# A change to a kernel

A Trainium2 kernel in raw Bass for eight cores. Each change is traced through the code before it is run; then its result is given, and at the end why.

## The inputs

From the reference program:

~~~python
kernel_name = 'mk_sandwich_d1_jaxref_2048_10ede5'
def setup_inputs(seed: int = 0):
    np.random.seed(seed)
    _w = jnp.asarray
    def _L0_attn_setup():
        import jax, jax.numpy as jnp
        import numpy as np
        EPS = 0.0001
        NEG_BIAS = 0.01
        key = jax.random.key(seed)
        ks = jax.random.split(key, 9)
        B, L, D_MODEL, HALF = (4, 4096, 2048, 32)
        return {'u': jax.random.normal(ks[0], (B, L, D_MODEL), dtype=jnp.float32), 'Lambda_unconstrained_re': jax.random.normal(ks[1], (HALF,), dtype=jnp.float32) * 0.1 - 1.0, 'Lambda_im': jax.random.normal(ks[2], (HALF,), dtype=jnp.float32) * 3.0, 'B_re': jax.random.normal(ks[3], (HALF, D_MODEL), dtype=jnp.float32) * 0.02, 'B_im': jax.random.normal(ks[4], (HALF, D_MODEL), dtype=jnp.float32) * 0.02, 'C_re': jax.random.normal(ks[5], (D_MODEL, HALF), dtype=jnp.float32) * 0.05, 'C_im': jax.random.normal(ks[6], (D_MODEL, HALF), dtype=jnp.float32) * 0.05, 'D': jax.random.normal(ks[7], (D_MODEL,), dtype=jnp.float32) * 0.1, 'log_Delta': jax.random.uniform(ks[8], (2 * HALF,), minval=-3.0, maxval=-1.0, dtype=jnp.float32)}
    _L0_attn_in = _L0_attn_setup()
    def _L0_ffn_setup():
        import jax, jax.numpy as jnp
        import numpy as np
        DIM = 2048
        HID = 5632
        ZERO_POINT = 128.0
        def _qlinear(x, wq, scale):
            W = (wq.astype(jnp.float32) - ZERO_POINT) * scale[:, None]
            return jnp.einsum('bsd,hd->bsh', x, W)
        key = jax.random.key(seed)
        ks = jax.random.split(key, 7)
        B, S = (4, 2048)
        sg = jax.random.uniform(ks[1], (HID,)) * (0.02 / np.sqrt(DIM)) + 0.0001
        su = jax.random.uniform(ks[3], (HID,)) * (0.02 / np.sqrt(DIM)) + 0.0001
        sd = jax.random.uniform(ks[5], (DIM,)) * (0.02 / np.sqrt(HID)) + 0.0001
        return {'x': jax.random.normal(ks[0], (B, S, DIM), dtype=jnp.float32), 'wq_gate': jax.random.randint(ks[2], (HID, DIM), 0, 256, dtype=jnp.int32), 's_gate': sg, 'wq_up': jax.random.randint(ks[4], (HID, DIM), 0, 256, dtype=jnp.int32), 's_up': su, 'wq_down': jax.random.randint(ks[6], (DIM, HID), 0, 256, dtype=jnp.int32), 's_down': sd}
    _L0_ffn_in = _L0_ffn_setup()
    _d = {
        "L0_attn_u": _L0_attn_in["u"],
        "L0_attn_Lambda_unconstrained_re": _L0_attn_in["Lambda_unconstrained_re"],
        "L0_attn_Lambda_im": _L0_attn_in["Lambda_im"],
        "L0_attn_B_re": _L0_attn_in["B_re"],
        "L0_attn_B_im": _L0_attn_in["B_im"],
        "L0_attn_C_re": _L0_attn_in["C_re"],
        "L0_attn_C_im": _L0_attn_in["C_im"],
        "L0_attn_D": _L0_attn_in["D"],
        "L0_attn_log_Delta": _L0_attn_in["log_Delta"],
        "L0_ffn_wq_gate": _L0_ffn_in["wq_gate"],
        "L0_ffn_s_gate": _L0_ffn_in["s_gate"],
        "L0_ffn_wq_up": _L0_ffn_in["wq_up"],
        "L0_ffn_s_up": _L0_ffn_in["s_up"],
        "L0_ffn_wq_down": _L0_ffn_in["wq_down"],
        "L0_ffn_s_down": _L0_ffn_in["s_down"],
    }
    _x0 = _d["L0_attn_u"]
    _d["L0_attn_u"] = jax.random.normal(jax.random.fold_in(jax.random.key(seed), 1), (4, 4096, 2048), dtype=_x0.dtype)
    del _x0
    return _d
~~~

## The kernel

This version passes the check below. Parts that the changes do not touch are left out, as marked.

~~~python
import contextlib
import numpy as np
import concourse.bass as bass
import concourse.mybir as mybir
from concourse.bass_utils import run_bass_kernel_spmd
F32 = mybir.dt.float32
BF16 = mybir.dt.bfloat16
U8 = mybir.dt.uint8
I32 = mybir.dt.int32
AF = mybir.ActivationFunctionType
ALU = mybir.AluOpType
B, L, D = 4, 4096, 2048
HID = 5632
NCH = 32
T = 2048
HB = 44
PI = float(np.pi)
TWO_PI = float(2.0 * np.pi)
EPS_LN = 1e-5
KB = 1024
PASS = (256, 512, 512, 512, 256)
NP = len(PASS)
NO = tuple(n // 128 for n in PASS)
OT = tuple(sum(NO[:i]) for i in range(NP))
BLK = 256
RING = tuple(4 if n == 256 else 2 for n in PASS)
FRONT = {4: (0, 1, 2, 3, 5, 6, 9, 10), 2: (0, 1, 2, 3)}
BUS = {4: (5, 7, 10, 14), 2: (5, 7)}
BACK = {4: (11, 15, 19, 23), 2: (11, 15)}
LASTSLOT = {4: 32, 2: 24}
OFF = (0, 2, 2, 2)
WD0_ISSUE = {4: 36, 2: 28}
WD0_CONV = (41, 43)
def build_program():
    nc = bass.Bass("TRN2", target_bir_lowering=False)
    d_in = {}
    def din(name, shape, dt):
        d_in[name] = nc.dram_tensor(name, shape, dt, kind="ExternalInput").ap()
    din("u", [T, D], F32)
    din("uprev", [T, D], F32)
    din("wg", [HB, 128, D], U8)
    din("wu", [HB, 128, D], U8)
    din("wd", [4, 128, HB * 512], U8)
    din("sg", [128, HB], F32)
    din("su", [128, HB], F32)
    din("sd", [128, D], F32)
    din("drep", [128, D], F32)
    din("bx", [128, D], F32)
    din("by", [128, D], F32)
    din("ca", [128, D], F32)
    din("cb", [128, D], F32)
    din("p3", [128, 3], F32)
    out_hbm = nc.dram_tensor("out", [T, D], F32, kind="ExternalOutput").ap()
    x1_spill = nc.dram_tensor("x1sp", [T, D], F32, kind="Internal").ap()
    st = contextlib.ExitStack()
    ARENA = 207 * KB
    arena = st.enter_context(nc.sbuf_tensor("arena", [128, ARENA], U8)).ap()
    def vf32(off_kb, n):
        off = int(off_kb * KB)
        assert off % 4 == 0 and off + 4 * n <= ARENA, (off_kb, n)
        return arena[:, off:off + 4 * n].bitcast(F32)
    def vbf(off_kb, n):
        off = int(off_kb * KB)
        assert off % 2 == 0 and off + 2 * n <= ARENA, (off_kb, n)
        return arena[:, off:off + 2 * n].bitcast(BF16)
    ubuf = [vf32(8 * i, 2048) for i in range(4)]
    t1buf = [vbf(32, 2048), vbf(36, 2048)]
    xnbuf = vbf(40, 2048)
    wdp = [vbf(11 * r, 5632) for r in range(4)]
    ybuf = [vf32(44, 2048), vf32(52, 2048)]
    x1t = [vf32(44, 2048), vf32(52, 2048)]
    t1T = [vbf(60, 4096), vbf(68, 4096)]
    prod = vf32(76, 256)
    zst = vf32(77, 256)
    cz = [vbf(78, 256), vbf(78.5, 256)]
    sz = [vbf(79, 256), vbf(79.5, 256)]
    h2 = [vbf(80, 512), vbf(81, 512)]
    bt = vbf(82, 2048)
    w1 = vbf(86, 2048)
    w2 = vbf(90, 2048)
    tab4 = vf32(94, 256)
    costab = vf32(95, 256)
    sintab = vf32(96, 256)
    rtab = vf32(97, 256)
    rmat = vf32(98, 128)
    id_f = vf32(98.5, 128)
    id_bf = vbf(99, 128)
    cols = vf32(99.25, 448)
    sdrep = vf32(101, 2048)
    xnt = [vbf(109, 8192), vbf(125, 8192)]
    Hbuf = vbf(141, 22528)
    drep = vbf(201, 2048)
    st4 = vf32(205, 96)
    sgbuf = vf32(205.5, HB)
    subuf = vf32(205.75, HB)
    wgb = [vbf(185, 2048), vbf(193, 2048), vbf(165, 2048), vbf(173, 2048)]
    wub = [vbf(189, 2048), vbf(197, 2048), vbf(169, 2048), vbf(177, 2048)]
    bxs = vf32(141, 2048)
    bys = vf32(149, 2048)
    b4 = vbf(157, 2048)
    cas = vf32(165, 2048)
    cbs = vf32(173, 2048)
    ph_p = vf32(125, 256)
    ph_q = vf32(126, 256)
    ph_r = vf32(127, 256)
    ph_i = arena[:, 128 * KB:129 * KB].bitcast(I32)
    iot = vf32(129, 256)
    t64 = vf32(130, 64)
    def y4(p, ti):
        if ti < 2:
            return vf32((109 if p % 2 == 0 else 125) + 8 * ti, 2048)
        return vf32(60 + 8 * (ti - 2), 2048)
    def col(i, n=1):
        return cols[:, i:i + n]
    mv_a = [col(0, 2), col(2, 2)]
    sd_a = [col(4), col(5)]
    rs_a = [col(6), col(7)]
    nm_a = [col(8), col(9)]
    mv_y = [col(10, 2), col(12, 2)]
    sd_y = [col(14), col(15)]
    rs_y = [col(16), col(17)]
    mv_x = [col(18, 2), col(20, 2)]
    sd_x = [col(22), col(23)]
    rs_x = [col(24), col(25)]
    nm_x = [col(26), col(27)]
    shift = col(28, 16)
    mv4 = col(44, 8)
    sd4 = col(52, 4)
    rs4 = col(56, 4)
    nm4 = col(60, 4)
    bi4 = col(64, 4)
    st_a = col(68, 24)
    st_y = col(92, 24)
    st_x = col(116, 24)
    p3 = col(140, 3)
    c_lunc, c_lim, c_logd = col(140), col(141), col(142)
    c_delta, c_ab, c_e2, c_l1 = col(143), col(144), col(145), col(146)
    c_mx, c_sp, c_lamre, c_lnr = col(147), col(148), col(149), col(150)
    c_theta, c_r, c_are, c_aim = col(151), col(152), col(153), col(154)
    c_c1, c_l2, c_den, c_rden = col(155), col(156), col(157), col(158)
    c_p, c_q, c_dre, c_dim = col(159), col(160), col(161), col(162)
    c_sdim, c_nsl, c_p2, c_q2 = col(163), col(164), col(165), col(166)
    c_eps, c_sgn, c_s1, c_m1, c_m2 = (col(167), col(168), col(169), col(170),
                                      col(171))
    zinit = col(172)
    ps = [st.enter_context(nc.psum_tensor(f"ps{i}", [128, 512], F32)).ap()
          for i in range(8)]
    psb = [x.bitcast(BF16) for x in ps]
    def ffn_bank(p, m):
        return ps[(0, 1, 2)[m % 3] + (0 if p % 2 == 0 else 4)]
    def s5_base(q):
        return 4 if q % 2 == 1 or q == 0 else 0
    def tr_bank(q, h):
        return psb[s5_base(q) + h]
    def bu_bank(q):
        return ps[s5_base(q) + 2]
    def y_bank(q, qu):
        return ps[s5_base(q) + 3] if qu % 2 == 0 else ps[7 - s5_base(q)]
    def s2_bank_ap(p, dg, ti):
        first = 4 if p % 2 == 0 else 0
        return ps[(first if dg % 2 == 0 else 4 - first) + ti]
    def sem(name):
        return st.enter_context(nc.semaphore(name))
    p3_in, b_in, c_in, k_in, d_rep_in = (sem("p3_in"), sem("b_in"),
                                         sem("c_in"), sem("k_in"),
                                         sem("d_rep_in"))
    u_in = [sem(f"u_in{i}") for i in range(4)]
    x1_out = [sem(f"x1_out{i}") for i in range(4)]
    x1_in = [sem(f"x1_in{i}") for i in range(2)]
    res_out = [sem(f"res_out{i}") for i in range(2)]
    wg_in = [sem(f"wg_in{i}") for i in range(4)]
    wu_in = [sem(f"wu_in{i}") for i in range(4)]
    wd_in = [sem(f"wd_in{i}") for i in range(4)]
    konst, signs, skip_ok = sem("konst"), sem("signs"), sem("skip_ok")
    coef, coef_a, bt_mm, bt_ev = (sem("coef"), sem("coef_a"), sem("bt_mm"),
                                  sem("bt_ev"))
    tabs_ok, phase_ok, sin_ok, b4_ok, w12_ok = (
        sem("tabs_ok"), sem("phase_ok"), sem("sin_ok"), sem("b4_ok"),
        sem("w12_ok"))
    a_st, a_mv, a_sd, a_rs, a_nm, a_app = (sem("a_st"), sem("a_mv"),
                                           sem("a_sd"), sem("a_rs"),
                                           sem("a_nm"), sem("a_app"))
    tp_mm, tp_ev, bu_mm, carry_mm = (sem("tp_mm"), sem("tp_ev"),
                                     sem("bu_mm"), sem("carry_mm"))
    rot_ok, carry_ok, scan_ok, cs_ok = (sem("rot_ok"), sem("carry_ok"),
                                        sem("scan_ok"), sem("cs_ok"))
    y_mm, y_ev, y_st, y_mv, y_sd, y_rs, y_sh = (
        sem("y_mm"), sem("y_ev"), sem("y_st"), sem("y_mv"), sem("y_sd"),
        sem("y_rs"), sem("y_sh"))
    x1_ok, x_st, x_mv, x_sd, x_rs, x_nm, xn_ok = (
        sem("x1_ok"), sem("x_st"), sem("x_mv"), sem("x_sd"), sem("x_rs"),
        sem("x_nm"), sem("xn_ok"))
    g_mm, u_mm, silu_ok, h_ok = (sem("g_mm"), sem("u_mm"), sem("silu_ok"),
                                 sem("h_ok"))
    wdz, s2_piece, s2_done, e_sc, e_st = (sem("wdz"), sem("s2_piece"),
                                          sem("s2_done"), sem("e_sc"),
                                          sem("e_st"))
    l4_mv, l4_sd, l4_rs, l4_nm, l4_bi, l4_app, res_ok = (
        sem("l4_mv"), sem("l4_sd"), sem("l4_rs"), sem("l4_nm"),
        sem("l4_bi"), sem("l4_app"), sem("res_ok"))
    def fi0(q):
        return 2 * OT[q]
    def own_tile(j):
        return (j // 2) % 2 == 1
    def row_tile(j):
        return 2 * (j // 4) + j % 2
    def front_of(k):
        return 4 * (k // 2) + 2 + k % 2
    def tile_buf(j):
        return row_tile(j) if own_tile(j) else 2 + j % 2
    uuse = {}
    ucnt = [0, 0, 0, 0]
    for q in range(NP):
        for j in range(2 * NO[q]):
            ucnt[tile_buf(j)] += 1
            uuse[fi0(q) + j] = (tile_buf(j), ucnt[tile_buf(j)])
    tj = {}
    for q in range(NP):
        for s in range(LASTSLOT[NO[q]] + 1):
            for j in range(2 * NO[q]):
                if s == FRONT[NO[q]][j] + 3:
                    tj["a", fi0(q) + j] = len(tj)
            for k in range(NO[q]):
                if s == BACK[NO[q]][k] + 8:
                    tj["x", OT[q] + k] = len(tj)
    wuse = {}
    wcnt = [0, 0, 0, 0]
    for p in range(NP):
        for hb in range(HB):
            b = hb % RING[p]
            wcnt[b] += 1
            wuse[p, hb] = (b, wcnt[b])
    spill = {}
    scnt = [0, 0, 0, 0]
    for q in range(NP):
        for k in range(NO[q]):
            scnt[k] += 1
            spill[OT[q] + k] = (k, scnt[k])
    def jobs_through(q):
        return max(n for (w, i), n in tj.items()
                   if (i < 2 * OT[q] + 2 * NO[q] if w == "a"
                       else i < OT[q] + NO[q])) + 1
    def s2n(p, dg, ti):
        return 4 * OT[p] + dg * NO[p] + ti + 1
    def blk0(q):
        return OT[q]
    def emit_sync(q_):
        def u_tile(q, j):
            fi = fi0(q) + j
            src = d_in["u"] if own_tile(j) else d_in["uprev"]
            r = OT[q] + row_tile(j)
            b = tile_buf(j)
            if j in (4, 5):
                q_.wait_ge(a_app, fi - 3)
            if j in (6, 7):
                q_.wait_ge(a_app, fi - 1)
            q_.dma_start(ubuf[b][:, :],
                         src[r * 128:(r + 1) * 128, :]).then_inc(
                             u_in[b], 16)
        def x1_store(q, k):
            go = OT[q] + k
            q_.wait_ge(x1_ok, go + 1)
            q_.dma_start(x1_spill[go * 128:(go + 1) * 128, :],
                         ubuf[spill[go][0]][:, :]).then_inc(
                             x1_out[spill[go][0]], 16)
        def x1_load(p, ti):
            go = OT[p] + ti
            q_.wait_ge(x1_out[spill[go][0]], 16 * spill[go][1])
            q_.dma_start(x1t[ti % 2][:, :],
                         x1_spill[go * 128:(go + 1) * 128, :]).then_inc(
                             x1_in[ti % 2], 16)
        def store(p, ti):
            go = OT[p] + ti
            q_.wait_ge(res_ok, go + 1)
            q_.dma_start(out_hbm[go * 128:(go + 1) * 128, :],
                         x1t[ti % 2][:, :]).then_inc(res_out[ti % 2], 16)
        q_.dma_start(p3, d_in["p3"]).then_inc(p3_in, 16)
        u_tile(0, 0)
        q_.dma_start(bxs[:, :], d_in["bx"]).then_inc(b_in, 16)
        q_.dma_start(bys[:, :], d_in["by"]).then_inc(b_in, 16)
        u_tile(0, 1)
        u_tile(0, 2)
        u_tile(0, 3)
        q_.dma_start(cas[:, :], d_in["ca"]).then_inc(c_in, 16)
        q_.dma_start(cbs[:, :], d_in["cb"]).then_inc(c_in, 16)
        q_.dma_start(sgbuf[:, :], d_in["sg"]).then_inc(k_in, 16)
        q_.dma_start(subuf[:, :], d_in["su"]).then_inc(k_in, 16)
        q_.dma_start(sdrep[:, :], d_in["sd"]).then_inc(k_in, 16)
        x1_store(0, 0)
        x1_store(0, 1)
        for p in range(NP):
            if p + 1 < NP:
                if p >= 1:
                    q_.wait_ge(s2_done, s2n(p - 1, 3, NO[p - 1] - 1))
                    for j in range(4):
                        u_tile(p + 1, j)
                else:
                    q_.wait_ge(xn_ok, OT[0] + NO[0])
                    for b in range(4):
                        if scnt_at(0, b):
                            q_.wait_ge(x1_out[b], 16 * scnt_at(0, b))
                    for j in range(4):
                        u_tile(1, j)
            if p >= 1:
                for ti in range(NO[p - 1]):
                    store(p - 1, ti)
                    if ti + 2 < NO[p - 1]:
                        go = OT[p - 1] + ti
                        q_.wait_ge(res_out[ti % 2],
                                   16 * (go // 2 + 1))
                        x1_load(p - 1, ti + 2)
            if p + 1 < NP:
                for j in range(4, 2 * NO[p + 1]):
                    u_tile(p + 1, j)
                for k in range(NO[p + 1]):
                    x1_store(p + 1, k)
            if p + 1 < NP:
                q_.wait_ge(x1_ok, OT[p + 1] + NO[p + 1])
            else:
                q_.wait_ge(res_out[0], 16 * (OT[p] // 2))
                q_.wait_ge(res_out[1], 16 * (OT[p] // 2))
            x1_load(p, 0)
            x1_load(p, 1)
        store(NP - 1, 0)
        store(NP - 1, 1)
        q_.wait_ge(res_out[0], 16 * 8)
        q_.wait_ge(res_out[1], 16 * 8)
        for b in range(4):
            q_.wait_ge(x1_out[b], 16 * scnt[b])
    def scnt_at(q, b):
        return sum(1 for go, (bb, n) in spill.items()
                   if bb == b and go < OT[q] + NO[q])
    def emit_gpsimd(g):
        g.memset(id_f[:, :], 1.0).then_inc(konst, 1)
        g.memset(id_bf[:, :], 1.0).then_inc(konst, 1)
        g.wait_ge(konst, 2)
        g.affine_select(id_f[:, :], id_f[:, :], pattern=[[-1, 128]],
                        compare_op=ALU.is_equal, fill=0.0, base=0,
                        channel_multiplier=1).then_inc(konst, 1)
        g.affine_select(id_bf[:, :], id_bf[:, :], pattern=[[-1, 128]],
                        compare_op=ALU.is_equal, fill=0.0, base=0,
                        channel_multiplier=1).then_inc(konst, 1)
        g.iota(iot[:, :], pattern=[[1, BLK]], base=1, channel_multiplier=0,
               allow_small_or_imprecise_dtypes=True).then_inc(konst, 1)
        g.memset(c_eps, EPS_LN).then_inc(konst, 1)
        g.memset(rmat[:, :], 0.0).then_inc(konst, 1)
        g.memset(rtab[:, :], 1.0).then_inc(konst, 1)
        g.memset(zinit, 0.0).then_inc(konst, 1)
        g.dma_start(drep[:, :], d_in["drep"]).then_inc(d_rep_in, 16)
        def weights(p, hb):
            b, n = wuse[p, hb]
            g.dma_start(wgb[b][:, :], d_in["wg"][hb, :, :]).then_inc(
                wg_in[b], 16)
            g.dma_start(wub[b][:, :], d_in["wu"][hb, :, :]).then_inc(
                wu_in[b], 16)
        def skip_term(go):
            q = max(i for i in range(NP) if OT[i] <= go)
            k = go - OT[q]
            fi = fi0(q) + front_of(k)
            g.wait_ge(a_app, fi + 1)
            if go == 0:
                g.wait_ge(d_rep_in, 16)
            if k >= 2:
                g.wait_ge(x1_ok, go - 1)
            elif q >= 2:
                g.wait_ge(res_out[0], 16 * ((OT[q - 2] + NO[q - 2]) // 2))
                g.wait_ge(res_out[1], 16 * ((OT[q - 2] + NO[q - 2]) // 2))
            elif q == 1:
                g.wait_ge(x1_ok, OT[0] + NO[0])
            g.tensor_tensor(ybuf[k % 2][:, :], t1buf[fi % 2][:, :],
                            drep[:, :], ALU.mult).then_inc(skip_ok, 1)
        def down_piece(p, dg, r):
            g.dma_start(wdp[r][:, :],
                        d_in["wd"][dg, :, 5632 * r:5632 * (r + 1)]).then_inc(
                            wd_in[r], 16)
        g.wait_ge(u_in[1], 16)
        g.wait_ge(u_in[3], 16)
        weights(0, 0)
        weights(0, 1)
        skip_term(0)
        skip_term(1)
        g.wait_ge(w12_ok, 2)
        weights(0, 2)
        weights(0, 3)
        for p in range(NP):
            for hb in range(HB):
                if hb + RING[p] < HB:
                    g.wait_ge(u_mm, p * HB + hb + 1)
                    weights(p, hb + RING[p])
                if p + 1 < NP:
                    s = hb - OFF[p]
                    for k in range(NO[p + 1]):
                        at = (FRONT[NO[p + 1]][front_of(k)] + 3 if k < 2
                              else BACK[NO[p + 1]][k - 2] + 5)
                        if s == at:
                            skip_term(OT[p + 1] + k)
                if hb == WD0_ISSUE[NO[min(p + 1, NP - 1)]]:
                    if p + 1 < NP:
                        g.wait_ge(tp_mm, 2 * jobs_through(p + 1))
                        g.wait_ge(xn_ok, OT[p + 1] + NO[p + 1])
                        g.wait_ge(skip_ok, OT[p + 1] + NO[p + 1])
                        for b in range(4):
                            if scnt_at(p + 1, b):
                                g.wait_ge(x1_out[b], 16 * scnt_at(p + 1, b))
                    for r in range(4):
                        down_piece(p, 0, r)
            if p + 1 < NP:
                g.wait_ge(u_mm, (p + 1) * HB)
                weights(p + 1, 0)
                weights(p + 1, 1)
            for dg in range(3):
                for r in range(4):
                    if r < 3:
                        g.wait_ge(s2_piece, (p * 4 + dg) * 3 + r + 1)
                    else:
                        g.wait_ge(s2_done, s2n(p, dg, NO[p] - 1))
                    down_piece(p, dg + 1, r)
            if p + 1 < NP and RING[p + 1] == 4:
                g.wait_ge(s2_done, s2n(p, 3, NO[p] - 1))
                weights(p + 1, 2)
                weights(p + 1, 3)
    def emit_scalar(s_):
        s_.wait_ge(p3_in, 16)
        s_.activation(c_delta, c_logd, AF.Exp).then_inc(coef_a, 1)
        s_.activation(c_ab, c_lunc, AF.Abs).then_inc(coef_a, 1)
        s_.wait_ge(coef_a, 2)
        s_.activation(c_e2, c_ab, AF.Exp, scale=-1.0).then_inc(coef_a, 1)
        s_.wait_ge(coef_a, 3)
        s_.activation(c_l1, c_e2, AF.Ln, bias=1.0).then_inc(coef_a, 1)
        s_.wait_ge(coef, 4)
        s_.activation(c_r, c_lnr, AF.Exp).then_inc(coef_a, 1)
        s_.wait_ge(phase_ok, 1)
        s_.activation(sintab[:, :], ph_p[:, :], AF.Sin).then_inc(sin_ok, 1)
        s_.activation(ph_q[:, :], ph_p[:, :], AF.Abs).then_inc(sin_ok, 1)
        s_.wait_ge(phase_ok, 2)
        s_.activation(costab[:, :], ph_r[:, :], AF.Sin).then_inc(sin_ok, 1)
        def sqrt_a(fi):
            s_.wait_ge(a_mv, fi + 1)
            if fi >= 2:
                s_.wait_ge(a_rs, fi - 1)
            s_.activation(sd_a[fi % 2], mv_a[fi % 2][:, 1:2], AF.Sqrt,
                          bias=c_eps).then_inc(a_sd, 1)
        def apply_a(q, j):
            fi = fi0(q) + j
            s_.wait_ge(a_nm, fi + 1)
            if fi >= 2:
                s_.wait_ge(tp_mm, 2 * tj["a", fi - 2] + 2)
                qq, jj = (q, j - 2) if j >= 2 else (q - 1,
                                                   2 * NO[q - 1] - 2 + j)
                if own_tile(jj):
                    s_.wait_ge(skip_ok, OT[qq] + row_tile(jj) + 1)
            if j < 2 and q >= 2:
                s_.wait_ge(s2_done, s2n(q - 2, 3, NO[q - 2] - 1))
            s_.activation(t1buf[fi % 2][:, :], ubuf[tile_buf(j)][:, :],
                          AF.Identity, scale=rs_a[fi % 2],
                          bias=nm_a[fi % 2]).then_inc(a_app, 1)
        def evac_a(q, j):
            fi = fi0(q) + j
            n = tj["a", fi]
            blk = fi // 2
            if blk >= 2:
                s_.wait_ge(bu_mm, blk - 1)
            if q >= 2 and j < 4:
                s_.wait_ge(res_ok, OT[q - 2] + NO[q - 2])
            for h in range(2):
                s_.wait_ge(tp_mm, 2 * n + h + 1)
                s_.activation(
                    t1T[blk % 2].rearrange("p (k t) -> p k t", k=16)[
                        :, 8 * h:8 * h + 8, (fi % 2) * 128:
                        (fi % 2) * 128 + 128],
                    tr_bank(q, h).rearrange("p (k t) -> p k t", k=8),
                    AF.Copy).then_inc(tp_ev, 1)
        def evac_x(q, k):
            n = tj["x", OT[q] + k]
            if k == 0 and q >= 2:
                s_.wait_ge(res_ok, OT[q - 2] + NO[q - 2])
            for h in range(2):
                s_.wait_ge(tp_mm, 2 * n + h + 1)
                s_.activation(
                    xnt[q % 2][:, 0:16 * PASS[q]].rearrange(
                        "p (k t) -> p k t", k=16)[
                        :, 8 * h:8 * h + 8, k * 128:k * 128 + 128],
                    tr_bank(q, h).rearrange("p (k t) -> p k t", k=8),
                    AF.Copy).then_inc(tp_ev, 1)
        def step(q, s, late):
            no, fr, bk = NO[q], FRONT[NO[q]], BACK[NO[q]]
            if not late:
                for j in range(2 * no):
                    if s == fr[j] + 1:
                        sqrt_a(fi0(q) + j)
                for k in range(no):
                    go = OT[q] + k
                    if s == bk[k] + 3:
                        s_.wait_ge(y_mv, go + 1)
                        if go >= 2:
                            s_.wait_ge(y_rs, go - 1)
                        s_.activation(sd_y[go % 2], mv_y[go % 2][:, 1:2],
                                      AF.Sqrt, bias=c_eps).then_inc(y_sd, 1)
                    if s == bk[k] + 6:
                        s_.wait_ge(x_mv, go + 1)
                        if go >= 2:
                            s_.wait_ge(x_rs, go - 1)
                        s_.activation(sd_x[go % 2], mv_x[go % 2][:, 1:2],
                                      AF.Sqrt, bias=c_eps).then_inc(x_sd, 1)
                for j in range(2 * no):
                    if s == fr[j] + 2:
                        apply_a(q, j)
                for k in range(no):
                    go = OT[q] + k
                    if s == bk[k] + 7:
                        s_.wait_ge(x_nm, go + 1)
                        if go >= 1:
                            s_.wait_ge(tp_mm, 2 * tj["x", go - 1] + 2)
                        s_.activation(xnbuf[:, :],
                                      ubuf[spill[go][0]][:, :], AF.Identity,
                                      scale=rs_x[go % 2],
                                      bias=nm_x[go % 2]).then_inc(xn_ok, 1)
            else:
                for j in range(2 * no):
                    if s == fr[j] + 3:
                        evac_a(q, j)
                for k in range(no):
                    if s == bk[k] + 8:
                        evac_x(q, k)
        def l4_root(p):
            s_.wait_ge(l4_mv, OT[p] + NO[p])
            s_.activation(sd4[:, 0:NO[p]],
                          mv4.rearrange("p (t c) -> p t c", c=2)[
                              :, 0:NO[p], 1],
                          AF.Sqrt, bias=c_eps).then_inc(l4_sd, 1)
        def l4_apply(p, ti):
            s_.wait_ge(l4_bi, p + 1)
            s_.activation(y4(p, ti)[:, :], y4(p, ti)[:, :], AF.Identity,
                          scale=rs4[:, ti:ti + 1],
                          bias=bi4[:, ti:ti + 1]).then_inc(l4_app, 1)
        for s in range(LASTSLOT[NO[0]]):
            step(0, s, False)
            step(0, s, True)
        s_.wait_ge(k_in, 48)
        for p in range(NP):
            for hb in range(HB):
                n = p * HB + hb
                if p >= 1:
                    if hb == 0:
                        l4_root(p - 1)
                    if hb < NO[p - 1]:
                        l4_apply(p - 1, hb)
                if p + 1 < NP:
                    step(p + 1, hb - OFF[p], False)
                s_.wait_ge(g_mm, n + 1)
                if n >= 2:
                    s_.wait_ge(h_ok, n - 1)
                s_.activation(h2[hb % 2][:, 0:PASS[p]],
                              ffn_bank(p, 2 * hb)[:, 0:PASS[p]], AF.Silu,
                              scale=sgbuf[:, hb:hb + 1]).then_inc(silu_ok, 1)
                if p + 1 < NP:
                    step(p + 1, hb - OFF[p], True)
        l4_root(NP - 1)
        for ti in range(NO[NP - 1]):
            l4_apply(NP - 1, ti)
    def emit_tensor(t):
        t.wait_ge(konst, 4)
        t.wait_ge(b4_ok, 1)
        for kt in range(16):
            tr = t.transpose(psb[kt // 8][:, (kt % 8) * 128:
                                          (kt % 8 + 1) * 128],
                             b4[:, kt * 128:(kt + 1) * 128], id_bf[:, :])
            if kt % 8 == 7:
                tr.then_inc(bt_mm, 1)
        def free_s5_banks(q):
            if q >= 2:
                t.wait_ge(e_st, s2n(q - 2, 3, NO[q - 2] - 1))
        def transposes(q, n, src, ready, count):
            t.wait_ge(ready, count)
            for h in range(2):
                if n >= 1:
                    t.wait_ge(tp_ev, 2 * (n - 1) + h + 1)
                for kk in range(8):
                    kt = 8 * h + kk
                    tr = t.transpose(tr_bank(q, h)[:, kk * 128:
                                                   (kk + 1) * 128],
                                     src[:, kt * 128:(kt + 1) * 128],
                                     id_bf[:, :])
                    if kk == 7:
# ... lines 585 to 600 left out
        def carry(q, b):
            blk = blk0(q) + b
            if blk == 0:
                t.wait_ge(tabs_ok, 4)
            t.wait_ge(scan_ok, blk + 1)
            t.matmul(bu_bank(q)[:, 511:512], rmat[:, :],
                     zst[:, BLK - 1:BLK], start=True,
                     stop=True).then_inc(carry_mm, 1)
# ... lines 609 to 657 left out
        for p in range(NP):
            n_tok = PASS[p]
            t.wait_ge(tp_ev, 2 * jobs_through(p))
            for hb in range(HB):
# ... lines 662 to 718 left out
    def emit_vector(v):
# ... lines 720 to 827 left out
        def transposed_b():
            for h in range(2):
                v.wait_ge(bt_mm, h + 1)
                v.tensor_copy(bt[:, 1024 * h:1024 * (h + 1)],
                              psb[h][:, :]).then_inc(bt_ev, 1)
        def output_matrix():
            v.wait_ge(c_in, 32)
            v.tensor_scalar(w1[:, :], cas[:, :], c_s1, None,
                            ALU.mult).then_inc(w12_ok, 1)
            v.tensor_scalar(w2[:, :], cbs[:, :], -2.0, None,
                            ALU.mult).then_inc(w12_ok, 1)
# ... lines 839 to 852 left out
        def norm_a(q, j):
            fi = fi0(q) + j
            v.wait_ge(a_sd, fi + 1)
            if fi >= 2:
                v.wait_ge(a_app, fi - 1)
            v.reciprocal(rs_a[fi % 2], sd_a[fi % 2]).then_inc(a_rs, 1)
            v.wait_ge(a_rs, fi + 1)
            v.scalar_tensor_tensor(nm_a[fi % 2], mv_a[fi % 2][:, 0:1], -1.0,
                                   rs_a[fi % 2], ALU.mult,
                                   ALU.mult).then_inc(a_nm, 1)
# ... lines 863 to 888 left out
        def carry_copy(q, b):
            blk = blk0(q) + b
            v.wait_ge(carry_mm, blk + 1)
            v.tensor_copy(zinit, bu_bank(q)[:, 511:512]).then_inc(carry_ok,
                                                                  1)
        def own_before(blk):
            n = 0
            for q in range(NP):
                for b in range(NO[q]):
                    if blk0(q) + b < blk and b % 2 == 1:
                        n += 1
            return n
        def y_evac(q, k, half):
            go = OT[q] + k
            if half == 0:
                v.wait_ge(skip_ok, go + 1)
            for qu in (2 * half, 2 * half + 1):
                v.wait_ge(y_mm, 4 * go + qu + 1)
                v.tensor_tensor(ybuf[k % 2][:, 512 * qu:512 * qu + 512],
                                y_bank(q, qu),
                                ybuf[k % 2][:, 512 * qu:512 * qu + 512],
                                ALU.add).then_inc(y_ev, 1)
# ... lines 911 to 923 left out
        def norm_y(q, k):
            go = OT[q] + k
            v.wait_ge(y_sd, go + 1)
            if go >= 2:
                v.wait_ge(x1_ok, go - 1)
            v.reciprocal(rs_y[go % 2], sd_y[go % 2]).then_inc(y_rs, 1)
            v.wait_ge(y_rs, go + 1)
            v.scalar_tensor_tensor(shift[:, go:go + 1], mv_y[go % 2][:, 0:1],
                                   -1.0, rs_y[go % 2], ALU.mult,
                                   ALU.mult).then_inc(y_sh, 1)
        def residual(q, k):
            go = OT[q] + k
            ub = ubuf[spill[go][0]]
            v.wait_ge(y_rs, go + 1)
            v.wait_ge(a_app, fi0(q) + front_of(k) + 1)
            v.scalar_tensor_tensor(ub[:, :], ybuf[k % 2][:, :],
                                   rs_y[go % 2], ub[:, :], ALU.mult,
                                   ALU.add).then_inc(x1_ok, 1)
# ... lines 942 to 954 left out
        def norm_x(q, k):
            go = OT[q] + k
            v.wait_ge(x_sd, go + 1)
            if go >= 2:
                v.wait_ge(xn_ok, go - 1)
            v.reciprocal(rs_x[go % 2], sd_x[go % 2]).then_inc(x_rs, 1)
            v.wait_ge(x_rs, go + 1)
            v.scalar_tensor_tensor(nm_x[go % 2], mv_x[go % 2][:, 0:1], -1.0,
                                   rs_x[go % 2], ALU.mult,
                                   ALU.mult).then_inc(x_nm, 1)
# ... lines 965 to 994 left out
        def hidden(p, hb):
            n = p * HB + hb
            v.wait_ge(u_mm, n + 1)
            v.wait_ge(silu_ok, n + 1)
            v.scalar_tensor_tensor(
                Hbuf[:, hb * PASS[p]:(hb + 1) * PASS[p]],
                ffn_bank(p, 2 * hb + 1)[:, 0:PASS[p]], subuf[:, hb:hb + 1],
                h2[hb % 2][:, 0:PASS[p]], ALU.mult, ALU.mult).then_inc(
                    h_ok, 1)
        def zero_point(p, dg, r):
            n = p * 4 + dg
            v.wait_ge(wd_in[r], 16 * (n + 1))
            v.tensor_scalar(wdp[r][:, :], wdp[r][:, :], -128.0, None,
                            ALU.add).then_inc(wdz, 1)
# ... lines 1009 to 1021 left out
        def l4_moments(p):
            v.wait_ge(e_st, s2n(p, 3, NO[p] - 1))
            if p >= 1:
                v.wait_ge(l4_app, OT[p])
            for ti in range(NO[p]):
                v.bn_aggr(mv4[:, 2 * ti:2 * ti + 2],
                          st4[:, ti * 24:(ti + 1) * 24]).then_inc(l4_mv, 1)
        def l4_norm(p):
            n = NO[p]
            mean = mv4.rearrange("p (t c) -> p t c", c=2)[:, 0:n, 0]
            v.wait_ge(l4_sd, p + 1)
            v.reciprocal(rs4[:, 0:n], sd4[:, 0:n]).then_inc(l4_rs, 1)
            v.wait_ge(l4_rs, p + 1)
            v.scalar_tensor_tensor(nm4[:, 0:n], mean, -1.0, rs4[:, 0:n],
                                   ALU.mult, ALU.mult).then_inc(l4_nm, 1)
            v.wait_ge(l4_nm, p + 1)
            v.tensor_tensor(bi4[:, 0:n], nm4[:, 0:n],
                            shift[:, OT[p]:OT[p] + n],
                            ALU.add).then_inc(l4_bi, 1)
        def result(p, ti):
            go = OT[p] + ti
            v.wait_ge(l4_app, go + 1)
            v.wait_ge(x1_in[ti % 2], 16 * (go // 2 + 1))
            v.tensor_tensor(x1t[ti % 2][:, :], y4(p, ti)[:, :],
                            x1t[ti % 2][:, :], ALU.add).then_inc(res_ok, 1)
# ... lines 1047 to 1080 left out
        for ti in range(NO[NP - 1]):
# ... lines 1082 to 1084 left out
        def _(q):
            emit_sync(q)
        @block.gpsimd
        def _(g):
            emit_gpsimd(g)
        @block.scalar
        def _(s):
            emit_scalar(s)
        @block.vector
        def _(v):
            emit_vector(v)
        @block.tensor
        def _(t):
            emit_tensor(t)
    st.close()
    return nc
def _u8view(wq_int32):
    a = np.ascontiguousarray(np.asarray(wq_int32))
    assert a.dtype == np.int32
    return np.ascontiguousarray(a.view(np.uint8)[..., ::4])
def _stage_w_hd(wq):
    a = _u8view(wq).reshape(HB, 128, 16, 128)
    a = np.ascontiguousarray(a.transpose(0, 3, 2, 1))
    return a.reshape(HB, 128, 2048)
def _stage_w_dh(wq):
    a = np.ascontiguousarray(_u8view(wq).T)
    a = a.reshape(HB, 128, 4, 512).transpose(2, 1, 0, 3)
    return np.ascontiguousarray(a).reshape(4, 128, HB * 512)
def _chunks(a, h):
    return np.ascontiguousarray(
        a.reshape(L // (2 * BLK), 2, BLK, D)[:, h].reshape(T, D))
def kernel(L0_attn_u, L0_attn_Lambda_unconstrained_re, L0_attn_Lambda_im,
# ... lines 1117 to 1139 left out
    p3 = np.ascontiguousarray(np.tile(np.stack([
# ... lines 1141 to 1163 left out
~~~

## The check

Each version is built for the chip and then run in the instruction-level simulator with its race detector on. The run must end, and the outputs must be finite and agree with the reference within bounds. A version can fail by a data race, a semaphore race, a deadlock, NaN or inf, wrong values, a read of memory that it has not written, or a refusal by the build. The simulator fills memory that was never written with NaN and refuses most reads of bytes that still belong to an earlier tile. The race detector takes semaphore waits and drains, with what follows from them, as order. Queue order serves between TensorE's matmuls and transposes, except in the row-tile case below; on another engine it does not order a compute instruction's write after an earlier compute instruction's read, whatever the distance. It also counts as data races, when nothing orders them, two engines on one PSUM bank and 32-partition quadrant, reads included; two matmuls from different row tiles of one tiling mode into one bank and quadrant; and two Pool instructions in which different Q7 cores both read or both write the same 16 partitions, the cores being counted from each operand's start partition. A wait on an engine's compute instruction covers its earlier compute instructions. Most reads of SBUF or PSUM bytes last written under another tensor's name are refused, padding included.

## Change 1, to the kernel above

~~~diff
--- before.py
+++ after.py
@@ -18,7 +18,7 @@
 TWO_PI = float(2.0 * np.pi)
 EPS_LN = 1e-5
 KB = 1024
-PASS = (256, 512, 512, 512, 256)
+PASS = (512, 512, 512, 512)
 NP = len(PASS)
 NO = tuple(n // 128 for n in PASS)
 OT = tuple(sum(NO[:i]) for i in range(NP))
@@ -286,8 +286,10 @@
         q_.dma_start(sgbuf[:, :], d_in["sg"]).then_inc(k_in, 16)
         q_.dma_start(subuf[:, :], d_in["su"]).then_inc(k_in, 16)
         q_.dma_start(sdrep[:, :], d_in["sd"]).then_inc(k_in, 16)
-        x1_store(0, 0)
-        x1_store(0, 1)
+        for j in range(4, 2 * NO[0]):
+            u_tile(0, j)
+        for k in range(NO[0]):
+            x1_store(0, k)
         for p in range(NP):
             if p + 1 < NP:
                 if p >= 1:
@@ -321,8 +323,12 @@
                 q_.wait_ge(res_out[1], 16 * (OT[p] // 2))
             x1_load(p, 0)
             x1_load(p, 1)
-        store(NP - 1, 0)
-        store(NP - 1, 1)
+        for ti in range(NO[NP - 1]):
+            store(NP - 1, ti)
+            if ti + 2 < NO[NP - 1]:
+                go = OT[NP - 1] + ti
+                q_.wait_ge(res_out[ti % 2], 16 * (go // 2 + 1))
+                x1_load(NP - 1, ti + 2)
         q_.wait_ge(res_out[0], 16 * 8)
         q_.wait_ge(res_out[1], 16 * 8)
         for b in range(4):
@@ -377,11 +383,11 @@
         g.wait_ge(u_in[3], 16)
         weights(0, 0)
         weights(0, 1)
-        skip_term(0)
-        skip_term(1)
+        for k in range(NO[0]):
+            skip_term(k)
         g.wait_ge(w12_ok, 2)
-        weights(0, 2)
-        weights(0, 3)
+        for hb in range(2, RING[0]):
+            weights(0, hb)
         for p in range(NP):
             for hb in range(HB):
                 if hb + RING[p] < HB:
~~~

### Trace

1. Hunks in order.
 - `PASS` becomes four entries of 512. Then NP=4, NO=(4,4,4,4), OT=(0,4,8,12), RING=(2,2,2,2). This reaches every derived table, Hbuf, xnt, y4 and the PSUM bank choices.
 - Sync prologue: adds `u_tile(0, 4..7)` and makes four `x1_store(0,k)`; touches u_in, a_app, x1_ok, x1_out, ubuf[2] and ubuf[3].
 - Sync tail: four stores, with `x1_load(3,2)` and `x1_load(3,3)` between; touches res_out, x1_in, x1t.
 - Pool prologue: `skip_term(0..3)`, then weights for `range(2, 2)`, which is empty; touches a_app, x1_ok, skip_ok, ybuf, wg_in, wu_in.

2. Constants. The pass lengths sum to 2048 tokens and 16 tiles, as before. `OFF` has four entries, and it is indexed only with p+1<NP in the printed lines. `shift` has 16 columns; st4 has 96, which is four times 24; mv4 has 8. Final waits of `16 * 8` on res_out: 16 stores split by `ti % 2` give 8 on each. scnt is 4 on each x1_out. These agree.

3. Prologue loads. tile_buf for j=0..7 gives 2,3,0,1,2,3,2,3. `u_tile(0,4)` waits a_app 1, j=5 waits 2, j=6 waits 5, j=7 waits 6. Does a load overwrite a tile still being read? Buffer 2 holds j=0, and a_app 1 is its apply. The statistics read feeds a_mv, a_sd, a_rs and a_nm before that apply, so it is earlier. Buffer 2 then holds j=4 (fi=4), and a_app 5 is its apply. The same holds for buffer 3 with 2 and 6. The residual of k=2 uses `ubuf[spill[2][0]]`, which is buffer 2, holding j=6, and front_of(2)=6. Matching.

4. Can Sync hang there? `u_tile(0,6)` needs apply j=4, which waits `skip_ok` 1 (jj=2). `skip_term(0)` needs a_app 3 and drep; drep's DMA is earlier on Pool. j=5 waits skip_ok 2 from `skip_term(1)`, a_app 4. `skip_term(2)` waits a_app 7 and x1_ok 1; `skip_term(3)` waits a_app 8 and x1_ok 2. Apply j=6 and j=7 have jj=4 and 5, previous-chunk tiles, so they ask no skip. x1_ok 1 needs tile 0's y chain and a_app 3, nothing later from Pool. The printed waits form no cycle. All cas, cbs and scale loads are issued before the first waiting load. Sync then waits x1_ok 1..4; those depend only on loads already issued.

5. Pool's early `wait_ge(u_in[3], 16)` now has further increments on u_in[3] (j=5, j=7) that do not depend on Pool passing it. Can j=5 help meet 16? The Trainium skill's DMA page warns that two DMAs in flight sharing a semaphore can fill each other's count. Here j=5 is issued only after a_app 2, and that apply reads the tile that j=1 loaded, by the consumer chain. The exact u_in wait in stats_a is left out; uuse is rebuilt with counts 1,2,3 for buffers 2 and 3. With j=1 fully landed first, only its sixteen increments meet this wait. u_in[1] is next incremented by pass 1, after xn_ok 4, which follows skip_ok and thus Pool. Closed.

6. ybuf reuse. ybuf[0] takes k=0, then k=2. `skip_term(2)` writes after x1_ok 1, the residual that reads tile 0's ybuf; statistics and y evacuation precede that residual through y_rs. For k=3, x1_ok 2. Pass 1's first two wait x1_ok 4. Ordered.

7. Hbuf in pass 0 is now 44*512*2 = 45056 bytes, 141 to 185 KB; previously it ended at 163. It newly covers cas (165-173) and cbs (173-181). Does `hidden` overwrite them while Vector may still read? At hb=24 the write starts at 141+24=165 KB. Queue order on Vector does not order that write. Pool waits `w12_ok` 2 before its main loop, then issues weights(0,2) there; tensor reads those before u_mm 3, and `hidden` waits u_mm. So every hidden with hb>=2 follows w12_ok. bxs, bys and b4 were within the old span: Hbuf at hb 0..19 now reaches 161. b4 is read by the transposes before b4's bank copies, earlier on TensorE than g_mm, and bxs/bys are read before b4_ok. Ordered.

8. Weight ring of 2 in pass 0: slots at 185-193 and 193-201 KB only, clear of Hbuf's end at 185. `weights(0,2)` waits u_mm 1, which frees slot 0. At hb=41, weights(0,43) goes to slot 1. After the loop, u_mm 44 and weights(1,0), weights(1,1). The `RING[p+1] == 4` branch never runs, so no slot 2 or 3 load falls in Hbuf. wuse gives 22 uses per slot per pass.

9. xnt[0] in pass 0 fills all 109-125 KB; evac_x writes `16 * PASS[q]` = 8192 columns. The printed names put no set-up buffer in 117-125; ph_p begins at 125. Scalar's prologue runs s=0..31, and BACK[4][3]+8=31, so the last evac_x is inside. Stage pieces on Tensor and Vector are left out; no verdict is drawn from them.

10. Pass 0 in the down product now makes y4(0,2) and y4(0,3) at 60-76, over t1T. Is pass 1's front finished with t1T? The wd load for dg 0 at hb=36 waits xn_ok 8 and tp_mm through pass 1, and xn_ok 8 follows all of pass 1's y products. Down products follow that load. Conversely, pass 2's `evac_a` with j<4 waits `res_ok` 4, so t1T is not refilled before y4(0,·) is read. `evac_x(2,0)` waits the same for xnt[0].

11. x1t. At p=0, x1_load(0,0) follows x1_ok 8, so ybuf is free. At p=1, store(0,0), then res_out[0] 16*1, then x1_load(0,2); likewise ti=1. skip_term(8) waits res_out 32 on both, which is two stores per parity. At p=3 the loads wait res_out 16*6=96: twelve stores, six per parity. In the tail, store(3,0) is go=12, wait 16*7=112, load of ti=2; store(3,1) waits 112 on the other. result(3,2) waits x1_in[0] 16*8, the eighth load of that parity. The spill's x1_out wait is inside x1_load. No stuck wait.

12. PSUM. Pass 0 down groups use banks 4..7 for even dg and 0..3 for odd dg. FFN 0 used 0..2 and S5 of pass 1 uses 4..7 and 3; the latter drained before step 10's load. S5 of pass 2 on banks 0..3 and 7 waits e_st s2n(0,3,3)=16. The Trainium skill's PSUM page requires separation by bank and quadrant, and these waits supply it where printed; down_evac is left out.

13. Wd timing: WD0_ISSUE[4]=36 precedes WD0_CONV 41 in each pass, including p=3 through `min(p+1,NP-1)`. jobs_through grows by 12 jobs per pass, and pass 1's x tiles finish by s=31, before 36.

14. Weighing. No fault is certain or possible on the printed lines. The riskiest new access is Hbuf over cas and cbs, closed by `g.wait_ge(w12_ok, 2)` ahead of weights(0,2) and hence u_mm 3. The remaining doubt is in the omitted prologue and step code, which may hold an assumption of two tiles. The forecast is that the version passes.

Verdict before the run: it passes the check (chance of passing: 83 in 100).

### Result

The version passed the check. It also gave the right result on a Trainium2 chip.

## Why change 1 passed

A near version failed with a data race:

~~~text
RaceCondition: Single-core race (core 0)
WRITE(arena) without proper synchronization with prior op WRITE(arena) that updates wg_in0 to 16, but this WRITE only waited on wg_in0 >= 0. Both are SDMA packets (numbered per (queue, engine) ring, over the whole run, in the order their producers registered them): prior is packets on SWDGE queue 0 (qPoolDynamic) engines 0,1,2,3,4,5,6,7,8,9,10,11,12,13,14,15 (#1 on engine 0); current is packets on SWDGE queue 0 (qPoolDynamic) engines 0,1,2,3,4,5,6,7,8,9,10,11,12,13,14,15 (#5 on engine 0): same ring (engine 0), but no packet from #1 up to (not including) #5 carries DMB or WB, and a bit on the l [cut]
[cut]
~~~

From that version to this one:

~~~diff
--- before.py
+++ after.py
@@ -287,6 +287,8 @@
         q_.dma_start(subuf[:, :], d_in["su"]).then_inc(k_in, 16)
         q_.dma_start(sdrep[:, :], d_in["sd"]).then_inc(k_in, 16)
-        x1_store(0, 0)
-        x1_store(0, 1)
+        for j in range(4, 2 * NO[0]):
+            u_tile(0, j)
+        for k in range(NO[0]):
+            x1_store(0, k)
         for p in range(NP):
             if p + 1 < NP:
@@ -322,6 +324,10 @@
             x1_load(p, 0)
             x1_load(p, 1)
-        store(NP - 1, 0)
-        store(NP - 1, 1)
+        for ti in range(NO[NP - 1]):
+            store(NP - 1, ti)
+            if ti + 2 < NO[NP - 1]:
+                go = OT[NP - 1] + ti
+                q_.wait_ge(res_out[ti % 2], 16 * (go // 2 + 1))
+                x1_load(NP - 1, ti + 2)
         q_.wait_ge(res_out[0], 16 * 8)
         q_.wait_ge(res_out[1], 16 * 8)
@@ -378,9 +384,9 @@
         weights(0, 0)
         weights(0, 1)
-        skip_term(0)
-        skip_term(1)
+        for k in range(NO[0]):
+            skip_term(k)
         g.wait_ge(w12_ok, 2)
-        weights(0, 2)
-        weights(0, 3)
+        for hb in range(2, RING[0]):
+            weights(0, hb)
         for p in range(NP):
             for hb in range(HB):
~~~

The easiest place to break is the reuse of weight slot 0. With `RING[0]` now 2, `wuse[0, 2]` is (0, 2) and `wuse[0, 3]` is (1, 2), so `weights(0, 2)` rewrites the bytes of `weights(0, 0)`. In the old first pass, with a ring of 4, the same calls went to slots 2 and 3 over `cas` and `cbs`, which is why `g.wait_ge(w12_ok, 2)` protected them.

The near version still issued both calls after that wait, which says nothing about slot 0. Its message fits: in Pool's queue `drep` is followed by four weight loads, the first raising `wg_in0` to 16 (#1), and the next write of that slot is #5, having waited on `wg_in0 >= 0`. The DMA page says one queue does not order two DMAs' writes.

Here `for hb in range(2, RING[0])` is empty. `weights(0, 2)` is issued only in the main loop after `g.wait_ge(u_mm, p * HB + hb + 1)`, that is `u_mm` 1, and `weights(0, 3)` after `u_mm` 2. The first load has then landed and been consumed, assuming the left-out matmul lines wait on `wg_in` and `wu_in`. The near version also lacked the added tile loads, stores and skip terms; their absence by itself was not run.

The trace in hindsight. The forecast was right. Step 8 decided it: "`weights(0,2)` waits u_mm 1, which frees slot 0", with the empty range from step 1.

Step 5 is false in part: it says the increments "(j=5, j=7)" do "not depend on Pool passing it". That holds for j=5 only; j=7 waits `a_app` 6, and that apply waits `skip_ok` 2, issued by Pool after its `u_in[3]` wait. The conclusion stands.

Step 7 rests on left-out matmul lines for "tensor reads those before u_mm 3", and step 12 on left-out `down_evac`. The pass settles the doubt in step 14 about the omitted prologue and `step` code for this run.

To carry over. When a pass-size change shortens a buffer ring, recompute the slot of every prologue preload and check that the wait before it covers the new slot's previous load and readers, not the bytes the old slot overlapped.
